# A change to a kernel

A Trainium2 kernel in raw Bass. Each change is traced through the code before it is run; then its result is given, and at the end why.

## The inputs

From the reference program:

~~~python
kernel_name = 'mk_xattn_ffn_d1_seqx_r4_236a9b'
_drawn_inputs = setup_inputs
def setup_inputs(seed: int=0):
    np.random.seed(seed)
    _w = jnp.asarray
    def _rec_inputs():
        import jax
        import jax.numpy as jnp
        _rk = jax.random.key(seed)
        x = -0.0002928 + 1 * jax.random.normal(jax.random.fold_in(_rk, 1), (2, 1024, 256), jnp.float32)
        _lenS = 1024 - jax.random.randint(jax.random.fold_in(_rk, 7), (2,), 0, max(1, 1024 // 4) + 1, jnp.int32)
        _lenS2 = 154 - jax.random.randint(jax.random.fold_in(_rk, 8), (2,), 0, max(1, 154 // 4) + 1, jnp.int32)
        _ctx_1024P = jax.random.normal(jax.random.fold_in(_rk, 11), (2, 16, 256), jnp.float32)
        _ctx_1024c = jax.random.dirichlet(jax.random.fold_in(_rk, 511), 0.3 * jnp.ones((16,), jnp.float32), (2, 154))
        _ctx_1024t = jnp.einsum('bsk,bkd->bsd', _ctx_1024c, _ctx_1024P)
        _ctx_1024t = _ctx_1024t * jax.lax.rsqrt(jnp.mean(jnp.square(_ctx_1024t)) + 1e-12) * 0.953939
        ctx_1024 = 0.000227908 + 0.99994 * (_ctx_1024t + 0.3 * jax.random.normal(jax.random.fold_in(_rk, 611), (2, 154, 256), jnp.float32))
        return (x, ctx_1024)
    x, ctx_1024 = _rec_inputs()
    def _L0_xattn_setup():
        import jax, jax.numpy as jnp
        import numpy as np
        HEADS = 16
        key = jax.random.key(seed)
        ks = jax.random.split(key, 6)
        b, n, m, dim = (2, 512, 128, 256)
        s = dim ** (-0.5)
        return {'x': jax.random.normal(ks[0], (b, n, dim), jnp.float32), 'mem': jax.random.normal(ks[1], (b, m, dim), jnp.float32), 'Wq': jax.random.normal(ks[2], (dim, dim), jnp.float32) * s, 'Wkv': jax.random.normal(ks[3], (dim, 2 * dim), jnp.float32) * s, 'Wout': jax.random.normal(ks[4], (dim, dim), jnp.float32) * s, 'bout': jnp.zeros((dim,), jnp.float32)}
    _L0_xattn_all = _L0_xattn_setup()
    _L0_xattn_in = {k: v for k, v in _L0_xattn_all.items() if k in ('Wq', 'Wkv', 'Wout', 'bout')}
    del _L0_xattn_all
    def _L0_ffn_setup():
        import jax, jax.numpy as jnp
        import numpy as np
        key = jax.random.key(seed)
        k0, k1, k2, k3 = jax.random.split(key, 4)
        B, S, D, F, E = (8, 512, 256, 512, 8)
        x = jax.random.normal(k0, (B, S, D), dtype=jnp.float32)
        Wg = jax.random.normal(k1, (D, E), dtype=jnp.float32) * 0.02
        W1 = jax.random.normal(k2, (E, D, F), dtype=jnp.float32) * 0.02
        W2 = jax.random.normal(k3, (E, F, D), dtype=jnp.float32) * 0.02
        return {'x': x, 'Wg': Wg, 'W1': W1, 'W2': W2}
    _L0_ffn_all = _L0_ffn_setup()
    _L0_ffn_in = {k: v for k, v in _L0_ffn_all.items() if k in ('Wg', 'W1', 'W2')}
    del _L0_ffn_all
    return {'x': x, 'ctx_1024': ctx_1024, 'L0_xattn_Wq': _L0_xattn_in['Wq'], 'L0_xattn_Wkv': _L0_xattn_in['Wkv'], 'L0_xattn_Wout': _L0_xattn_in['Wout'], 'L0_xattn_bout': _L0_xattn_in['bout'], 'L0_ffn_Wg': _L0_ffn_in['Wg'], 'L0_ffn_W1': _L0_ffn_in['W1'], 'L0_ffn_W2': _L0_ffn_in['W2']}
def setup_inputs(seed=0):
    import zlib
    import numpy as np
    out = dict(_drawn_inputs(seed))
    spreads = {'L0_xattn_bout': (0.0, 0.1)}
    factors = {'L0_ffn_Wg': 4.095, 'L0_ffn_W1': 3.907, 'L0_ffn_W2': 3.83}
    for name, (base, spread) in spreads.items():
        noise = np.random.default_rng([zlib.crc32(name.encode()), seed]).standard_normal(out[name].shape)
        drawn = base * np.exp(spread * noise) if base else spread * noise
        out[name] = jnp.asarray(drawn.astype(out[name].dtype))
    for name, factor in factors.items():
        out[name] = (out[name] * factor).astype(out[name].dtype)
    return out
~~~

## The kernel

This version passes the check below. Parts that the changes do not touch are left out, as marked.

~~~python
from contextlib import ExitStack
import concourse.bass as bass
from concourse import mybir
F32 = mybir.dt.float32
BF16 = mybir.dt.bfloat16
I32 = mybir.dt.int32
U32 = mybir.dt.uint32
U16 = mybir.dt.uint16
ALU = mybir.AluOpType
ACT = mybir.ActivationFunctionType
AX = mybir.AxisListType
P = 128
NB = 2
S = 1024
M = 154
D = 256
# ... lines 17 to 25 left out
T = NB * S
TT = T // P
E = 8
F = 512
FT = F // P
CAP = T // E
NS = (T + E * (P - 1)) // P + 1
# ... lines 33 to 42 left out
XW = 2 * D
RING = 4
XRING = 6
NST = 3
NS = -(-NS // RING) * RING
NS_MOST = (T // P + E // 2) // RING * RING
# ... lines 49 to 96 left out
def xattn_ffn(nc, x, ctx, Wq, Wkv, Wout, bout, Wg, W1, W2, out, rows_d, qd, kd, sums_d, recs_d, force_shift=False):
    es = ExitStack()
    with es:
        def sb(name, shape, dt=F32):
            return es.enter_context(nc.sbuf_tensor(name, shape, dt))
        def sem(name):
            return es.enter_context(nc.semaphore(name))
# ... lines 104 to 106 left out
        wts = sb("wts", [P, E * KT * F + E * FT * D])
# ... lines 108 to 110 left out
        v_all = wts[:, E * KT * F + E * FT * D - VN:].rearrange("p (b t n) -> p b t n", b=NB, t=JT)
        E_EARLY = (E * FT * D - VN) // (FT * D)
# ... lines 113 to 149 left out
        flat_t = sb("pbuf", [P, TT * XW])
# ... lines 151 to 170 left out
        before = sb("before", [P, P], BF16)
# ... lines 172 to 192 left out
        ps = es.enter_context(nc.psum_tensor("ps", [P, 4096], F32))
        def bank(i):
            return ps[:, 512 * i:512 * i + 512]
# ... lines 196 to 206 left out
        xs_in = [sem(f"xs_in{i}") for i in range(XRING)]
        sent = [sem(f"sent{i}") for i in range(RING)]
# ... lines 209 to 257 left out
        scaled = sem("scaled")
        pv_upper = sem("pv_upper")
        last_raw = sem("last_raw")
        flip_ready = sem("flip_ready")
        on_done = sem("on_done")
        back_ready = sem("back_ready")
        back_done = sem("back_done")
        wo_ready = sem("wo_ready")
        x1_done = sem("x1_done")
        xn2s_done = sem("xn2s_done")
        refined = sem("refined")
        ve2_done = sem("ve2_done")
        sqrt2_done = sem("sqrt2_done")
        mean_made = sem("mean_made")
        wgc_done = sem("wgc_done")
        woT_done = sem("woT_done")
        extra_done = sem("extra_done")
        lxT_done = sem("lxT_done")
        lx_done = sem("lx_done")
        lsub_done = sem("lsub_done")
        lexp_done = sem("lexp_done")
        probs_done = sem("probs_done")
        pt_ready = sem("pt_ready")
        cand_made = sem("cand_made")
        cmp_made = sem("cmp_made")
        cnt_done = sem("cnt_done")
        acnt_done = sem("acnt_done")
        tot_ready = sem("tot_ready")
        sel_done = sem("sel_done")
        selT_ready = sem("selT_ready")
        ind_done = sem("ind_done")
        tot_there = sem("tot_there")
        tot_done = sem("tot_done")
        n_ready = sem("n_ready")
        route_made = sem("route_made")
        size_done = sem("size_done")
        rank_ready = sem("rank_ready")
        of_tile_done = sem("of_tile_done")
        tile_v_done = sem("tile_v_done")
        row_v_done = sem("row_v_done")
        selT_read = sem("selT_read")
        gint_made = sem("gint_made")
        gate_cut = sem("gate_cut")
        gate_there = sem("gate_there")
        gate_v_done = sem("gate_v_done")
        gates_ready = sem("gates_ready")
        texp_done = sem("texp_done")
        tile_made = sem("tile_made")
        slots_ready = sem("slots_ready")
        idx_done = sem("idx_done")
        index_there = sem("index_there")
        fx_ready = sem("fx_ready")
        fx_done = sem("fx_done")
        fh_ready = sem("fh_ready")
# ... lines 312 to 317 stand in the diff
            q = [[("q", b, m, n0, 512) for n0 in range(0, S, 512)] for m in range(KT)]
            k = [[("k", b, m, a, z - a) for (a, z) in ((0, M), (M, M + 512), (M + 512, J))] for m in range(KT)]
            v = [("v", b, t) for t in range(0, JT, 2)]
            flip = [[("t", b, q4, c) for c in range(KT)] for q4 in range(2)]
            return q, k, v, flip
        q0, k0, v0, flip0 = jobs_of(0)
        q1, k1, v1, flip1 = jobs_of(1)
        JOBS = ([("c", 0), ("c", 1), k0[0][0], k0[1][0]] + flip0[0] + [k1[0][0], k1[1][0],
                q0[0][0], v0[0], k0[0][1], ("s", 0), ("w", 0)] + flip0[1]
                + [v0[1], q0[0][1], k0[0][2], q0[1][0], k0[1][1], v0[2], q0[1][1], ("g", 0), k0[1][2], v0[3]] + flip1[0]
                + [v0[4], ("l", 0), q1[0][0]] + flip1[1]
                + [k1[0][1], ("m", 0), q1[1][0], ("n", 0), q1[0][1], k1[1][1], k1[0][2], v1[0], ("o", 0), q1[1][1], ("l", 1),
                   k1[1][2], v1[1], ("m", 1), v1[2], v1[3], v1[4], ("n", 1), ("o", 1)])
        NBK = 8
        def job_bank(jn):
            return bank((jn - len(JOBS)) % NBK)
        def flipped(b, end):
            q4s = min(end - M - 1, S - 1) // 512 + 1 if end > M else 0
            return 1 + max(i for i, jn in enumerate(TR) if JOBS[jn][1] == b and (JOBS[jn][0] == "c" or JOBS[jn][2] < q4s))
        QK = [n for n, j in enumerate(JOBS) if j[0] in "qk"]
        TR = [n for n, j in enumerate(JOBS) if j[0] in "tc"]
        def pieces_until(b, m):
            return 1 + max(i for i, jn in enumerate(QK) if JOBS[jn][1] == b and JOBS[jn][2] <= m)
        VJ = [n for n, j in enumerate(JOBS) if j[0] == "v"]
        PER_HALF = 5
        PER_B = PER_HALF * KT
        def n2_col(i):
            kind, b, m, n0, w = JOBS[QK[i]]
            return b * PER_B + m * PER_HALF + (n0 // 512 if kind == "q" else S // 512 + (n0 + 512 - M) // 512)
        assert sorted(n2_col(i) for i in range(len(QK))) == list(range(len(QK)))
        def stores(slot, n):
            return len([i for i in range(n) if i % NPIECES == slot])
        work_at = [0]
        def work(n):
            a = mid[:, work_at[0]:work_at[0] + n]
            work_at[0] += n
            assert work_at[0] <= NB * NG * S
            return a
        of_tile = work(TT * NS // 2).bitcast(BF16).rearrange("p (t n) -> p t n", t=TT)
        token_v = work(2 * TT * NS // 2).bitcast(BF16).rearrange("p (t c n) -> p t c n", t=TT, c=2)
        gate_v = work(TT * 3 * NS // 2).bitcast(BF16).rearrange("p (t c n) -> p t c n", t=TT, c=3)
        in_tile = [work(RUN * P // 2).bitcast(BF16).rearrange("p (c i) -> p c i", i=RUN) for _ in range(TT // RUN)]
        xT_sb = [work(D) for _ in range(2)]
        hT_sb = [work(F) for _ in range(2)]
        y_sb = [work(D) for _ in range(RING)]
        xs_sb = [work(XW) for _ in range(XRING)]
        WTILES = list(range(QT)) + [12, 13, 14, 15, 8, 9, 10, 11]
        WBANK = [0, 1, 2, 3, 1, 7, 2, 3] + [1, 7, 2, 3] * 2
        BACK = [0, 6]
        HC = GH * HD
        on_sb = piece_f[:, 0:2 * 5 * HC].rearrange("p (a c) -> p a c", a=2)
        w2c_sb = [flat[:, FT * D * (4 + i):FT * D * (5 + i)] for i in range(2)]
        w1c_sb = [piece_f[:, i * KT * F:(i + 1) * KT * F] for i in range(2)]
# ... lines 371 to 400 left out
        r_exp = rwork(1, NS)
# ... lines 402 to 409 left out
        r_mark = rwork(1, NS)
        r_tilev = rwork(1, TT * NS // 2).bitcast(BF16).rearrange("p (t n) -> p t n", t=TT)
        gate_ps = bank(6)[:, 0:3 * TT].rearrange("p (c t) -> p c t", c=3)
        fcol_n = flat[:, QT * D:QT * D + RUN * P // 2].bitcast(BF16).rearrange("p (c i) -> p c i", i=RUN)
        none_v = flat[:, QT * D + RUN * P // 2:QT * D + RUN * P // 2 + NS].bitcast(BF16)
        r_tx = rwork(2, NS * E)
        lower_e = rwork(2, P // 2).bitcast(BF16)
        ident_2 = rwork(2, P // 2).bitcast(BF16)
        slot_tok = sb("slot_tok", [P, NS], U32)
        slot_gate = sb("slot_gate", [P, NS])
        more = sb("more", [P, 1], I32)
        r_texp = sb("r_texp", [P, NS], I32)
# ... lines 422 to 425 left out
        r_cmp = [flat[:, FT * D * 6 + i * P:FT * D * 6 + (i + 1) * P] for i in range(2 * UPPER)]
# ... lines 427 to 446 left out
        def _(sp):
# ... lines 448 to 489 left out
            def second_weights(es):
                weights(es, FT * D, w2_sb, W2, w2_in, FT)
# ... lines 492 to 558 left out
            for u in range(RING):
                sp.wait_ge(sent[u], 16 * (NS_MOST // RING))
            with sp.If(fl > 0):
                for u in range(RING):
                    sp.wait_ge(sent[u], 16 * (NS // RING))
        @blk.gpsimd
        def _(pool):
# ... lines 566 to 616 left out
            def scale(g):
                b, k, at = g // NG, g % NG // 2, GH * HD * (g % 2)
                pool.wait_ge(v_in, min(g + 4, 2 * NG))
                pool.wait_ge(packed, 16 * GH * (g + 1))
                pool.wait_ge(den_in, 16 * GH * (g + 1))
                if g + 2 < 2 * NG:
                    pool.wait_ge(mask_done, (g + 2) * ((NSTEP - 1) * GH) + (NARROW - 1) * GH)
                for n0 in range(0, S, S // SCALE_CUTS):
                    mine = pk[at:at + GH * HD, b, k, n0:n0 + S // SCALE_CUTS]
                    last = nc.gpsimd.tensor_tensor(mine, mine, den[at:at + GH * HD, n0:n0 + S // SCALE_CUTS], ALU.mult)
                last.then_inc(scaled, 1)
                pool.wait_ge(scaled, g + 1)
            for g in range(2 * NG - 1):
                if g + 2 < 2 * NG:
                    pool.wait_ge(pv_done, (g + 1) * NSTEP + 2)
                    load_v(g % 2, (g + 2) // NG, (g + 2) % NG // 2)
                if g > 0:
                    scale(g - 1)
            scale(2 * NG - 2)
            pool.wait_ge(pv_done, 2 * NG * NSTEP + 2)
            nc.gpsimd.memset(r_one, 1.0).then_inc(route_made, 1)
            nc.gpsimd.memset(r_keep, 1.0).then_inc(route_made, 1)
            nc.gpsimd.memset(r_ind[:, 0:TT], 0.0).then_inc(route_made, 1)
            nc.gpsimd.tensor_tensor(lower_e, before[:, :], prev_e[:, :], ALU.subtract).then_inc(route_made, 1)
            nc.gpsimd.memset(none_v[:, 0:NS], float(T // P)).then_inc(route_made, 1)
            nc.gpsimd.memset(none_v[:, NS:], 0.0).then_inc(route_made, 1)
            nc.gpsimd.tensor_scalar(ident_2, ident_b[:, :], 2.0, None, ALU.mult).then_inc(route_made, 1)
            nc.gpsimd.tensor_scalar(fcol_n, fcol[:, :, None].broadcast_to([P, P, RUN]), -1.0, None, ALU.mult).then_inc(route_made, 1)
            nc.gpsimd.tensor_scalar(r_mark, fcol[:, 0:NS], float(P), TO_TILES, ALU.mult, ALU.add).then_inc(route_made, 1)
            nc.gpsimd.tensor_scalar(r_tilev, fcol[:, 0:TT, None].broadcast_to([P, TT, NS]), float(P), float(T),
                                    ALU.mult, ALU.subtract).then_inc(route_made, 1)
            pool.wait_ge(route_made, 10)
            nc.gpsimd.memset(r_keep.rearrange("p (t e) -> p t e", e=E)[:, :, 0:1], 0.0).then_inc(route_made, 1)
            nc.gpsimd.tensor_scalar(lower_e, lower_e, 1.0 / TT, None, ALU.mult).then_inc(route_made, 1)
            for half in range(2):
                pool.wait_ge(cand_made, 1 + UPPER * half)
                for n, w in enumerate(WEIGHTS[half]):
                    if n + 1 < UPPER:
                        for j in range(1, 3):
                            nc.gpsimd.tensor_scalar(r_cmp[2 * n + j - 1], r_key[half], 1.0 / w, (3 - j) / 4.0, ALU.mult,
                                                    ALU.add).then_inc(cmp_made, 1)
            pool.wait_ge(gint_made, 1)
            gate = r_gint.bitcast(F32)
            nc.gpsimd.tensor_copy(r_gs[:, 0, :], gate).then_inc(gate_cut, 1)
            pool.wait_ge(gate_cut, 1)
            nc.gpsimd.tensor_tensor(r_gate, gate, r_gs[:, 0, :], ALU.subtract).then_inc(gate_cut, 1)
            pool.wait_ge(gate_cut, 2)
            nc.gpsimd.tensor_copy(r_gs[:, 1, :], r_gate).then_inc(gate_cut, 1)
            pool.wait_ge(gate_cut, 3)
            nc.gpsimd.tensor_tensor(r_gs[:, 2, :], r_gate, r_gs[:, 1, :], ALU.subtract).then_inc(gate_cut, 1)
            pool.wait_ge(idx_done, 1)
            pool.wait_ge(rows_sent, 16 * 2 * (TT // 4))
            def take(k):
                pool.sem_inc(index_there, 1)
                pool.indirect_dma_start(xs_sb[k % XRING], None, rows_d[:, :], bass.IndirectOffsetOnAxis(slot_tok[:, k:k + 1], 0),
# ... lines 672 to 686 stand in the diff
            fl = pool.value_load(more[0:1, 0:1], min_val=0, max_val=1)
            with pool.If(fl > 0):
                for k in range(NS_MOST, NS):
                    take(k)
                for k in range(NS_MOST, NS):
                    give(k)
        @blk.scalar
        def _(act):
            def root(c):
                act.wait_ge(ve_done, c + 1)
                nc.scalar.activation(rstd[:, 4 * c:4 * c + 4], ve[:, 4 * c:4 * c + 4], ACT.Sqrt).then_inc(sqrt_done, 1)
            act.wait_ge(ones_made, 1)
            nc.scalar.activation(warm[:, 0:1], ones_b[0:1, 0:1], ACT.Sqrt)
            act.dma_start(ctx_sb[:, :, 0, :], ctx[:, 0:P, :].rearrange("b p d -> p b d")).then_inc(ctx_in, 16)
            act.dma_start(ctx_sb[0:M - P, :, 1, :], ctx[:, P:M, :].rearrange("b p d -> p b d")).then_inc(ctx_in, 16)
            root(0)
            nqk = nt = 0
            part_due = None
            def square(i):
                w = JOBS[QK[i]][4]
                act.wait_ge(hi_done, i + 1)
                if i >= NSQ:
                    act.wait_ge(norm_done, i - NSQ + 1)
                nc.scalar.activation(sq[:, i % NSQ, 0:w], piece[:, i % NPIECES, 0, 0:w], ACT.Square).then_inc(sq_done, 1)
            for jn, job in enumerate(JOBS):
                if job[0] in "nosgm":
                    continue
                act.wait_ge(proj_ready, jn + 1)
                bk, b = job_bank(jn), job[1]
                if job[0] == "t":
                    q4, k = job[2], job[3]
                    nc.scalar.copy(xcT[:, b, k, M + 512 * q4:M + 512 * q4 + 512], bk).then_inc(tr_done, 1)
                    nt += 1
                    if nt == KT:
                        root(1)
                elif job[0] == "w":
                    nc.scalar.copy(woT, bk.rearrange("p (k n) -> p k n", k=KT)).then_inc(woT_done, 1)
                elif job[0] == "l":
                    nc.scalar.copy(lxT, bk[:, 0:S // 4]).then_inc(lxT_done, 1)
                elif job[0] == "c":
                    nc.scalar.copy(xcT[:, b, :, 0:M], bk[:, 0:KT * M].rearrange("p (k n) -> p k n", k=KT)).then_inc(tr_done, 1)
                elif job[0] == "v":
                    nc.scalar.copy(v_all[:, b, job[2]:job[2] + 2, :], bk.rearrange("p (t n) -> p t n", t=2)).then_inc(vcopy_done, 1)
                else:
                    w, sl = job[4], nqk % NPIECES
                    if nqk >= NPIECES:
                        act.wait_ge(qk_out[sl], 16 * (nqk // NPIECES))
                    nc.scalar.copy(piece[:, sl, 0, 0:w], bk[:, 0:w]).then_inc(hi_done, 1)
                if part_due is not None:
                    square(part_due)
                    part_due = None
                if job[0] in "qk":
                    part_due = nqk
# ... lines 740 to 767 left out
            def take_back(n, half):
                act.wait_ge(back_ready, n + 1)
                nc.scalar.copy(pk[GH * HD:P, 1, 1, 512 * half:512 * half + 512],
                               bank(BACK[half])[GH * HD:P, :]).then_inc(back_done, 1)
# ... lines 772 to 784 left out
            act.sem_inc(fx_done, 2)
            act.sem_inc(fg_done, 2)
# ... lines 787 to 817 left out
            def ffn_x(k):
                act.wait_ge(fx_ready, k + 1)
                act.wait_ge(fh_ready, k + 1)
                nc.scalar.copy(xT_sb[k % 2], bank(k % 2)[:, 0:D]).then_inc(fx_done, 1)
            def ffn_h(k):
                act.wait_ge(fh_ready, k + 1 + 2)
                act.wait_ge(fy_ready, k + 1)
                nc.scalar.activation(hT_sb[k % 2], bank(2 + k % 2), ACT.Gelu).then_inc(fg_done, 1)
            def tiles(k0, k1):
# ... lines 827 to 830 left out
                for k in range(k0, k1):
                    ffn_h(k)
                    if k0 < k < k1 - 1:
                        ffn_x(k + 1)
                    if k + 2 < k1:
                        ffn_w(k + 2)
            tiles(0, NS_MOST)
            fl = act.value_load(more[0:1, 0:1], min_val=0, max_val=1)
            with act.If(fl > 0):
                tiles(NS_MOST, NS)
        @blk.tensor
        def _(pe):
            pe.sem_inc(exp_done, NST)
            pe.sem_inc(pv_done, 2)
            pe.sem_inc(fh_ready, 2)
            pe.sem_inc(fy_ready, 2)
# ... lines 847 to 1070 left out
            def wout(n):
                t, b = WTILES[n], WTILES[n] // QT
                at = t % QT * P
                for k in range(KT):
                    last = nc.tensor.matmul(bank(WBANK[n])[:, 0:D + E], pk[:, b, k, at:at + P], wout_sb[:, k, :],
# ... lines 1076 to 1084 left out
            def flip(n, half):
                pe.wait_ge(last_raw, n + 1)
                for i in range(4):
                    at = (4 * half + i) * P
                    last = nc.tensor.transpose(bank(4 + half)[:, i * P:(i + 1) * P], raw[:, at:at + P], ident[:, :])
                last.then_inc(flip_ready, 1)
            def back(n, half):
                pe.wait_ge(on_done, n + 1)
                for i in range(4):
                    last = nc.tensor.transpose(bank(BACK[half])[:, i * P:(i + 1) * P], on_sb[:, half, i * HC:(i + 2) * HC], ident[:, :])
# ... lines 1095 to 1116 left out
            def keep_running(n):
                for _ in range(n):
                    nc.tensor.matmul(bank(4)[:, 0:P], ones_b[:, :], same_e[:, :], start=True, stop=True)
            keep_running(72)
            pe.wait_ge(probs_done, 1)
            nc.tensor.transpose(bank(0)[:, 0:P], r_probs, ident[:, :]).then_inc(pt_ready, 1)
            keep_running(12)
            for i in range(ROUNDS):
                at = bank(1 + i % 2)[:, 0:3]
# ... lines 1126 to 1132 left out
            at = bank(5)[:, 0:1]
            nc.tensor.matmul(at, ones_b[:, :], offset_b[:, 3:4], start=True, stop=False, skip_group_check=True)
            pe.wait_ge(acnt_done, ROUNDS + 1)
            nc.tensor.matmul(at, same_h[:, :], lt_n[:, 0:1], start=False, stop=False, skip_group_check=True)
            pe.wait_ge(cnt_done, ROUNDS + 1)
            nc.tensor.matmul(at, same_h[:, :], eq_n[:, 0:1], start=False, stop=False, skip_group_check=True)
            nc.tensor.matmul(at, prev_e[:, :], eq_n[:, 0:1], start=False, stop=True, skip_group_check=True).then_inc(tot_ready, 1)
            keep_running(9)
            pe.wait_ge(sel_done, 1)
            nc.tensor.matmul(bank(6)[:, 0:P], r_sel, ident_2, start=True, stop=True).then_inc(selT_ready, 1)
            keep_running(18)
            pe.wait_ge(ind_done, 1)
            nc.tensor.matmul(bank(2)[:, 0:P], r_ind[:, TT:], ones_b[:, :], start=True, stop=True).then_inc(tot_there, 1)
            rank = bank(1)[:, 0:TE]
            nc.tensor.matmul(rank, before[:, :], r_ind[:, TT:], start=True, stop=False, skip_group_check=True)
            nc.tensor.matmul(rank, unbefore, r_ind[:, 0:TE], start=False, stop=False, skip_group_check=True)
            pe.wait_ge(tot_done, 1)
            nc.tensor.matmul(bank(0)[:, 0:1], same_s[:, :], r_tot[:, 0:1], start=True, stop=True)
            nc.tensor.matmul(bank(0)[:, E:2 * E], r_tot, same_s[:, 0:TE:TT], start=True, stop=True).then_inc(n_ready, 1)
            nc.tensor.matmul(rank, r_tot, prev_s, start=False, stop=False, skip_group_check=True)
            keep_running(6)
            pe.wait_ge(size_done, 1)
            nc.tensor.matmul(rank, r_size, lower_e, start=False, stop=True, skip_group_check=True).then_inc(rank_ready, 1)
            keep_running(28)
            pe.wait_ge(tile_v_done, 1)
            nc.tensor.matmul(bank(3)[:, 0:2 * NS], ones_b[:, :], none_v, start=True, stop=False, skip_group_check=True)
            pe.wait_ge(row_v_done, 1)
            for t in range(TT):
                pe.wait_ge(tile_made, t // RUN + 1)
                last = nc.tensor.matmul(bank(3)[:, 0:2 * NS], in_tile[t // RUN][:, :, t % RUN],
                                        token_v[:, t, :, :].rearrange("p c n -> p (c n)"), start=False, stop=(t == TT - 1),
                                        skip_group_check=True)
            last.then_inc(slots_ready, 1)
            keep_running(36)
            pe.wait_ge(gate_v_done, 1)
            for t in range(TT):
                last = nc.tensor.matmul(bank(5)[:, 0:3 * NS], in_tile[t // RUN][:, :, t % RUN],
                                        gate_v[:, t, :, :].rearrange("p c n -> p (c n)"), start=(t == 0), stop=(t == TT - 1))
            last.then_inc(gates_ready, 1)
            keep_running(28)
            def ffn_xt(k):
                pe.wait_ge(xs_in[k % XRING], 16 * (k // XRING + 1))
                pe.wait_ge(fx_done, k + 1)
                for kk in range(KT):
                    last = nc.tensor.transpose(bank(k % 2)[:, kk * P:(kk + 1) * P], xs_sb[k % XRING][:, kk * P:(kk + 1) * P],
                                               ident[:, :])
                last.then_inc(fx_ready, 1)
            def ffn_w1(k, chunks=range(FT)):
                pe.wait_ge(fw_done, k + 1)
                pe.wait_ge(fx_done, k + 1 + 2)
                pe.wait_ge(fg_done, k + 1)
                for c in chunks:
                    for kk in range(KT):
                        last = nc.tensor.matmul(bank(2 + k % 2)[:, c * P:(c + 1) * P],
                                                w1c_sb[k % 2][:, kk * F + c * P:kk * F + (c + 1) * P],
# ... lines 1188 to 1201 stand in the diff
                if k0 == 0:
                    keep_running(6)
                ffn_w1(k0, range(FT - 2))
                ffn_xt(k0 + 1)
                ffn_w1(k0, range(FT - 2, FT))
                for k in range(k0, k1):
                    if k + 1 < k1:
# ... lines 1209 to 1215 stand in the diff
                tiles(NS_MOST, NS)
        @blk.vector
        def _(v):
            steps = [0]
            def seq(ins):
                steps[0] += 1
                ins.then_inc(dve_step, 1)
                v.wait_ge(dve_step, steps[0])
            v.sem_inc(fy_done, 2)
            for pa in range(2):
                v.sem_inc(mx_done[pa], 2)
            nc.vector.memset(xcT[:, :, :, J:JP], 0.0).then_inc(pad_done, 1)
            def count(ins):
                steps[0] += 1
                ins.then_inc(dve_step, 1)
            def statistics(t, src):
                seq(nc.vector.bn_stats(stats[:, t, :], src))
                nc.vector.bn_aggr(mv[:, t, :], stats[:, t, :]).then_inc(dve_step, 1)
                steps[0] += 1
            def variances(c, done):
                v.wait_ge(dve_step, steps[0])
                nc.vector.tensor_scalar_add(ve[:, 4 * c:4 * c + 4], mv[:, 4 * c:4 * c + 4, 1], EPS).then_inc(done, 1)
            def refine(c, rooted):
                a, w = rstd[:, 4 * c:4 * c + 4], nt1[:, 4 * c:4 * c + 4]
                v.wait_ge(rooted, c + 1)
                seq(nc.vector.reciprocal(a, a))
                seq(nc.vector.scalar_tensor_tensor(w, a, -0.5, a, ALU.mult, ALU.mult))
                seq(nc.vector.tensor_tensor(w, w, ve[:, 4 * c:4 * c + 4], ALU.mult))
                seq(nc.vector.scalar_tensor_tensor(a, w, 1.5, a, ALU.add, ALU.mult))
            def scale_rows(tiles, src, dst, done):
                for t in tiles:
                    nc.vector.tensor_scalar(dst(t), src(t), mv[:, t, 0:1], rstd[:, t:t + 1],
                                            ALU.subtract, ALU.mult).then_inc(done, 1)
            def normalise(c, rooted, src, dst, done):
                refine(c, rooted)
                scale_rows(range(4 * c, 4 * c + 4), src, dst, done)
            def stats_of(c):
                for t in range(4 * c, 4 * c + 4):
                    if t == 0:
                        v.wait_ge(x_first, 16)
                    elif t in (2, 4, 8, 12):
                        v.wait_ge(x_in[c], 16)
                    nc.vector.bn_stats(stats[:, t, :], xres[:, t, :]).then_inc(dve_step, 1)
                    steps[0] += 1
            def means_of(c):
                v.wait_ge(dve_step, steps[0])
                for t in range(4 * c, 4 * c + 4):
                    nc.vector.bn_aggr(mv[:, t, :], stats[:, t, :]).then_inc(dve_step, 1)
                    steps[0] += 1
                variances(c, ve_done)
            def stats_in(c):
                stats_of(c)
                means_of(c)
# ... lines 1269 to 1312 left out
            def order_constants():
                indices(None, 0)
                seq(nc.vector.tensor_scalar(before[:, :], fcol[:, :], frow[:, 0:1], None, ALU.is_gt))
                seq(nc.vector.tensor_tensor(prev_e[:, :], before[:, :], same_e[:, :], ALU.mult))
# ... lines 1317 to 1324 left out
            def count_constants():
                seq(nc.vector.tensor_scalar(same_h[:, :], same_e[:, :], -0.5, None, ALU.mult))
                seq(nc.vector.tensor_scalar(unbefore, before[:, :], -1.0, None, ALU.mult))
# ... lines 1328 to 1336 left out
            def count_over(b):
# ... lines 1338 to 1342 left out
                seq(nc.vector.tensor_tensor(bnd[:, 2 * KT:3 * KT], peaks[:, :, 0], peaks[:, :, 1], ALU.mult))
                nc.vector.tensor_scalar(bnd[:, 3 * KT:4 * KT], bnd[:, 2 * KT:3 * KT], limit, 0.0, ALU.is_gt, ALU.add,
# ... lines 1345 to 1349 left out
            def centre_gates():
# ... lines 1351 to 1353 left out
                nc.vector.tensor_tensor(wgc[:, :, 0:E], wg_sb[:, :, :], job_bank(jn)[:, None, 0:E].broadcast_to([P, KT, E]),
                                        ALU.add).then_inc(wgc_done, 1)
            def fold_gates():
# ... lines 1357 to 1360 left out
                seq(nc.vector.tensor_tensor(std1, ve[:, :], rstd[:, :], ALU.mult))
            def first_logits(b):
# ... lines 1363 to 1366 left out
                seq(nc.vector.tensor_tensor(mine.rearrange("p (c i) e -> p c i e", i=2),
                                            job_bank(jn)[:, 0:2 * P].rearrange("p (i c e) -> p c i e", i=2, c=4)[:, :, :, 0:E],
                                            std1[:, b * QT:(b + 1) * QT].rearrange("p (c i) -> p c i", i=2)[:, :, :, None]
                                            .broadcast_to([P, 4, 2, E]), ALU.mult))
                nc.vector.tensor_tensor(mine, mine, bw[:, None, :].broadcast_to([P, QT, E]), ALU.add).then_inc(lx_done, 1)
            def add_bias(n):
                if n == 0:
                    v.wait_ge(bias_in, 16)
                nc.vector.tensor_tensor(xres[:, 2 * n:2 * n + 2, :], xres[:, 2 * n:2 * n + 2, :],
                                        bias[:, None, :].broadcast_to([P, 2, D]), ALU.add).then_inc(biased, 1)
# ... lines 1377 to 1442 left out
            def masks(g0):
# ... lines 1444 to 1446 left out
                for s in range(1, NSTEP):
# ... lines 1448 to 1455 left out
                    for r in range(GH):
                        v.wait_ge(exp_done, (g0 * NSTEP + s) * GH + r + 1 + NST)
                        for (t, q0, c0) in STEPS[s]:
                            if t == SHORT:
                                if r == GH - 1:
                                    a = pbuf[:, s % 2, r, c0:c0 + SHORT_KEYS]
                                    last = nc.vector.scalar_tensor_tensor(a, a, 3.0e38, seen_short[:, 0:SHORT_KEYS], ALU.min, ALU.mult)
# ... lines 1463 to 1468 left out
                            last = nc.vector.scalar_tensor_tensor(a, a, 3.0e38, seen[:, off:off + w], ALU.min, ALU.mult)
# ... lines 1470 to 1491 left out
            def x1_row(n):
                t = WTILES[n]
                v.wait_ge(wo_ready, n + 1)
                nc.vector.tensor_tensor(xe[:, t, :], xe[:, t, :], bank(WBANK[n])[:, 0:D + E], ALU.add).then_inc(x1_done, 1)
# ... lines 1496 to 1516 left out
            def divide(n, half):
                v.wait_ge(flip_ready, n + 1)
                src = bank(4 + half).rearrange("p (g c) -> p g c", c=VC)
                seq(nc.vector.reciprocal(rec[:, half, :], src[:, :, HD]))
                nc.vector.tensor_tensor(on_sb[:, half, HC:].rearrange("p (g d) -> p g d", d=HD), src[:, :, 0:HD],
                                        rec[:, half, :, None].broadcast_to([P, 4 * GH, HD]), ALU.mult).then_inc(on_done, 1)
# ... lines 1523 to 1559 left out
            seq(nc.vector.scalar_tensor_tensor(nt1[:, :], rstd[:, :], -0.5, rstd[:, :], ALU.mult, ALU.mult))
            seq(nc.vector.tensor_tensor(nt1[:, :], nt1[:, :], ve[:, :], ALU.mult))
            seq(nc.vector.scalar_tensor_tensor(rstd[:, :], nt1[:, :], 1.5, rstd[:, :], ALU.add, ALU.mult))
            nc.vector.tensor_tensor(pr, pr, rstd[:, :, None].broadcast_to([P, TT, E]), ALU.mult).then_inc(lsub_done, 1)
            nc.vector.scalar_tensor_tensor(shift2[:, :], mv[:, :, 0], -1.0, rstd[:, :], ALU.mult, ALU.mult).then_inc(refined, 1)
# ... lines 1565 to 1567 left out
            nc.vector.scalar_tensor_tensor(pr, pr, 0.5, r_max[:, :, None].broadcast_to([P, TT, E]),
                                           ALU.mult, ALU.mult).then_inc(probs_done, 1)
            v.wait_ge(pt_ready, 1)
            bits = bank(0)[:, 0:P].bitcast(I32)
            seq(nc.vector.tensor_scalar(r_int, bits, LOW, None, ALU.logical_shift_right))
            nc.vector.tensor_scalar(r_key[0], r_int, 0.5, None, ALU.add).then_inc(cand_made, 1)
            v.wait_ge(cand_made, 1)
            i = 0
            for half, weights in enumerate(WEIGHTS):
                if half == 1:
                    nc.vector.scalar_tensor_tensor(r_key[1], r_key[0], cand[:, :], r_low, ALU.subtract, ALU.add).then_inc(cand_made, 1)
                    v.wait_ge(cand_made, i + 1)
                for n, w in enumerate(weights):
                    for j in range(1, 3):
                        if n == 0:
                            last = nc.vector.tensor_scalar(r_junk[j], r_key[half], j * w, 0.0, ALU.is_ge, ALU.add,
                                                           accum_out=cnt_d[:, j - 1:j])
                        else:
                            v.wait_ge(cmp_made, 2 * (i - 1 - half) + j)
                            last = nc.vector.tensor_scalar(r_junk[j], r_cmp[2 * (n - 1) + j - 1], cand[:, :], 0.0, ALU.is_ge, ALU.add,
                                                           accum_out=cnt_d[:, j - 1:j])
                    last.then_inc(cnt_done, 1)
                    if i == 0:
                        seq(nc.vector.tensor_scalar(r_int, bits, (1 << LOW) - 1, None, ALU.bitwise_and))
                        seq(nc.vector.tensor_scalar(r_low, r_int, 0.5 / (1 << LOW), 0.25 + 0.25 / (1 << LOW), ALU.mult, ALU.add))
                    if n:
                        count(nc.vector.tensor_scalar(nxt[:, :], cand[:, :], 4.0, -2.25, ALU.mult, ALU.add))
# ... lines 1595 to 1597 left out
                    moved = nc.vector.tensor_scalar(ndig[:, :], bank(1 + i % 2)[:, 0:3], float(CAP) - 0.5, nxt[:, :] if n else 0.75,
                                                    ALU.is_ge, ALU.add, accum_out=cand[:, :])
# ... lines 1600 to 1607 left out
            nc.vector.tensor_scalar(r_eq, r_cmp[2 * (ROUNDS - UPPER) - 1], cand[:, :], 0.0, ALU.is_equal, ALU.add,
                                    accum_out=eq_n[:, 0:1]).then_inc(cnt_done, 1)
            v.wait_ge(cnt_done, ROUNDS + 1)
            seq(nc.vector.tensor_tensor_scan(r_scan, r_one, r_eq, 0.0, ALU.mult, ALU.add))
            v.wait_ge(acnt_done, ROUNDS + 1)
            seq(nc.vector.scalar_tensor_tensor(r_order, r_side, APART, r_scan, ALU.mult, ALU.add))
            v.wait_ge(tot_ready, ROUNDS + 1)
            nc.vector.tensor_scalar(r_sel, r_order, bank(5)[:, 0:1], float(CAP), ALU.add, ALU.is_le).then_inc(sel_done, 1)
            v.wait_ge(selT_ready, 1)
            held3 = r_held.rearrange("p (t e) -> p t e", e=E)
            peak3 = r_peak.rearrange("p (t e) -> p t e", e=E)
            t3 = r_tmp.rearrange("p (e t) -> p t e", e=E)
            nc.vector.tensor_tensor(held3.bitcast(I32), bank(6)[:, 0:P].rearrange("p (e t) -> p t e", e=E).bitcast(I32), pr.bitcast(I32),
                                    ALU.bitwise_or).then_inc(selT_read, 1)
            v.wait_ge(selT_read, 1)
            seq(nc.vector.tensor_tensor_scan(r_peak, r_keep, r_held, 0.0, ALU.mult, ALU.max))
            nc.vector.tensor_tensor(r_ind3[:, 1:, :], peak3.rearrange("p t e -> p e t"),
                                    peak3[:, :, E - 1:E].rearrange("p t e -> p e t").broadcast_to([P, E, TT]), ALU.is_equal).then_inc(ind_done, 1)
            v.wait_ge(ind_done, 1)
            count(nc.vector.tensor_tensor(r_hot, r_ind[:, TT:], r_ind[:, 0:TE], ALU.subtract))
            v.wait_ge(tot_there, 1)
            nc.vector.tensor_copy(r_tot, bank(2)[:, 0:P]).then_inc(tot_done, 1)
            v.wait_ge(tot_done, 1)
            nc.vector.tensor_scalar(r_gint, peak3[:, :, E - 1].bitcast(I32), (1 << 30) - 1, None, ALU.bitwise_and).then_inc(gint_made, 1)
            v.wait_ge(n_ready, 1)
            seq(nc.vector.tensor_scalar(r_base, bank(0)[:, 0:1], P / 2 - 0.5, TO_TILES, ALU.add, ALU.add))
            nc.vector.tensor_scalar(r_size, zeros_b[:, :], r_base, TO_TILES, ALU.add, ALU.subtract).then_inc(size_done, 1)
            v.wait_ge(size_done, 1)
            count(nc.vector.tensor_scalar(r_nt, bank(0)[:, E:2 * E], P / 2 - 0.5, TO_TILES, ALU.add, ALU.add))
            v.wait_ge(rank_ready, 1)
            seq(nc.vector.tensor_tensor(r_tmp, bank(1)[:, 0:TE], r_hot, ALU.mult))
            seq(nc.vector.reduce_sum(r_pos, t3, AX.X))
            seq(nc.vector.tensor_scalar(r_up, r_pos, -(P / 2 - 0.5), TO_TILES, ALU.add, ALU.add))
            nc.vector.tensor_tensor(of_tile, r_up[:, :, None].broadcast_to([P, TT, NS]), r_mark[:, None, :].broadcast_to([P, TT, NS]),
                                    ALU.is_equal).then_inc(of_tile_done, 1)
            seq(nc.vector.scalar_tensor_tensor(r_lo, r_up, TO_TILES, r_pos, ALU.subtract, ALU.subtract))
            v.wait_ge(of_tile_done, 1)
            nc.vector.tensor_tensor(token_v[:, :, 0, :], of_tile, r_tilev, ALU.mult).then_inc(tile_v_done, 1)
            for i in range(TT // RUN):
                nc.vector.tensor_tensor(in_tile[i], fcol_n, r_lo[:, None, RUN * i:RUN * (i + 1)].broadcast_to([P, P, RUN]),
                                        ALU.is_equal).then_inc(tile_made, 1)
            seq(nc.vector.tensor_scalar(r_nt, r_nt, TO_TILES, 1.0 / P, ALU.subtract, ALU.mult))
            count(nc.vector.tensor_tensor_scan(r_end, r_one[:, 0:E], r_nt, 0.0, ALU.mult, ALU.add))
            v.wait_ge(slots_ready, 1)
            with nc.allow_low_precision(reason="sums of two whole numbers, at most 2 * T"):
                nc.vector.tensor_reduce(slot_tok[:, :], bank(3)[:, 0:2 * NS].rearrange("p (c n) -> p n c", c=2), AX.X,
                                        ALU.add).then_inc(idx_done, 1)
            v.wait_ge(dve_step, steps[0])
            tx = r_tx.rearrange("p (j e) -> p j e", e=E)
            seq(nc.vector.tensor_tensor(tx, r_end[:, None, :].broadcast_to([P, NS, E]),
                                        fcol[:, 0:NS, None].broadcast_to([P, NS, E]), ALU.is_le))
            seq(nc.vector.reduce_sum(r_exp, tx, AX.X))
            nc.vector.tensor_scalar(r_texp[:, :], r_exp, float(E - 1), None, ALU.min).then_inc(texp_done, 1)
            nc.vector.tensor_scalar(more[:, :], r_end[:, E - 1:E], float(NS_MOST), None, ALU.is_gt).then_inc(texp_done, 1)
            v.wait_ge(gate_there, 1)
            nc.vector.tensor_tensor(gate_v, of_tile[:, :, None, :].broadcast_to([P, TT, 3, NS]),
                                    gate_ps.rearrange("p c t -> p t c")[:, :, :, None].broadcast_to([P, TT, 3, NS]), ALU.mult).then_inc(gate_v_done, 1)
            v.wait_ge(gates_ready, 1)
            seq(nc.vector.tensor_scalar(slot_gate[:, :], bank(5)[:, 0:NS], 2.0, None, ALU.mult))
# ... lines 1667 to 1679 stand in the diff
                nc.vector.tensor_copy(w2c_sb[k % 2], w2_sb[:, bass.ds(e * (FT * D), FT * D)]).then_inc(fv_done, 1)
            def tiles(k0, k1):
# ... lines 1682 to 1688 stand in the diff
            v.wait_ge(rows_sent, 16 * 2 * (TT // 4))
            v.wait_ge(texp_done, 2)
            tiles(0, NS_MOST)
            v.wait_ge(texp_done, 2)
            fl = v.value_load(more[0:1, 0:1], min_val=0, max_val=1)
            with v.If(fl > 0):
                tiles(NS_MOST, NS)
_INS = ["x", "ctx_1024", "L0_xattn_Wq", "L0_xattn_Wkv", "L0_xattn_Wout", "L0_xattn_bout",
        "L0_ffn_Wg", "L0_ffn_W1", "L0_ffn_W2"]
_OUTS = [((NB, S, D), "float32")]
_SCRATCH = [("token_rows", (T, XW), F32),
            ("q_cut", (NB, KT, 3, P, S), BF16),
            ("k_cut", (NB, KT, 3, P, J), BF16),
            ("sums", (NB * NG, GH, S), F32),
            ("reciprocals", (NB * NG, GH, S), F32)]
def kernel(**inputs):
    import numpy as _np
    import concourse.bacc as _bacc
    from concourse.bass_utils import run_bass_kernel_spmd as _run
    nc = _bacc.Bacc("TRN2", target_bir_lowering=False, num_devices=1)
    arrays, args = {}, []
    for name in _INS:
        a = _np.ascontiguousarray(inputs[name])
        arrays[f"in_{name}"] = a
        args.append(nc.dram_tensor(f"in_{name}", a.shape, mybir.dt.from_np(a.dtype), kind="ExternalInput").ap())
    for i, (shape, dtype) in enumerate(_OUTS):
        args.append(nc.dram_tensor(f"out_{i}", shape, mybir.dt.from_np(_np.dtype(dtype)), kind="ExternalOutput").ap())
    for name, shape, dtype in _SCRATCH:
        args.append(nc.dram_tensor(name, shape, dtype, kind="Internal").ap())
    xattn_ffn(nc, *args)
    r = _run(nc, [arrays], core_ids=[0])
    return r.results[0]["out_0"]
~~~

## The check

Each version is built for the chip and then run in the instruction-level simulator with its race detector on. The run must end, and the outputs must be finite and agree with the reference within bounds. A version can fail by a data race, a semaphore race, a deadlock, NaN or inf, wrong values, a read of memory that it has not written, or a refusal by the build. The simulator fills memory that was never written with NaN and refuses most reads of bytes that still belong to an earlier tile.

## Change 1, to the kernel above

~~~diff
--- before.py
+++ after.py
@@ -312,6 +312,8 @@
         fg_done = sem("fg_done")
         fw_done = sem("fw_done")
         fv_done = sem("fv_done")
+        fy_first = sem("fy_first")
+        y_first = sem("y_first")
         fy_ready = sem("fy_ready")
         fy_done = sem("fy_done")
         def jobs_of(b):
@@ -672,15 +674,17 @@
                                         bounds_check=T - 1, oob_is_err=False).then_inc(xs_in[k % XRING], 16)
             out_rows = out.rearrange("b s d -> (b s) d")
             def give(k):
+                pool.sem_inc(index_there, 1)
+                if k in (NS_MOST - 1, NS - 1):
+                    pool.wait_ge(y_first, 1 if k == NS_MOST - 1 else 2)
                 pool.wait_ge(fy_done, k + 1 + 2)
-                pool.sem_inc(index_there, 1)
                 pool.indirect_dma_start(out_rows, bass.IndirectOffsetOnAxis(slot_tok[:, k:k + 1], 0), y_sb[k % RING], None,
                                         bounds_check=T - 1, oob_is_err=False).then_inc(sent[k % RING], 16)
             for k in range(XRING):
                 take(k)
             for k in range(NS_MOST):
-                pool.wait_ge(fy_done, k + 1 + 2)
                 if k + XRING < NS_MOST:
+                    pool.wait_ge(fy_done, k + 1 + 2)
                     take(k + XRING)
                 give(k)
             pool.wait_ge(texp_done, 2)
@@ -1188,14 +1192,16 @@
                                                 xT_sb[k % 2][:, kk * P:(kk + 1) * P], start=(kk == 0), stop=(kk == KT - 1))
                 if c == FT - 1:
                     last.then_inc(fh_ready, 1)
-            def ffn_w2(k):
+            def ffn_w2(k, cuts=1):
                 pe.wait_ge(fv_done, k + 1)
                 pe.wait_ge(fg_done, k + 1 + 2)
                 pe.wait_ge(fy_done, k + 1)
-                for kk in range(FT):
-                    last = nc.tensor.matmul(bank(6 + k % 2)[:, 0:D], hT_sb[k % 2][:, kk * P:(kk + 1) * P],
-                                            w2c_sb[k % 2][:, kk * D:(kk + 1) * D], start=(kk == 0), stop=(kk == FT - 1))
-                last.then_inc(fy_ready, 1)
+                w = D // cuts
+                for a in range(0, D, w):
+                    for kk in range(FT):
+                        last = nc.tensor.matmul(bank(4 if a else 6 + k % 2)[:, 0:w], hT_sb[k % 2][:, kk * P:(kk + 1) * P],
+                                                w2c_sb[k % 2][:, kk * D + a:kk * D + a + w], start=(kk == 0), stop=(kk == FT - 1))
+                    last.then_inc(fy_ready if a + w == D else fy_first, 1)
             pe.wait_ge(texp_done, 2)
             def tiles(k0, k1):
                 ffn_xt(k0)
@@ -1209,7 +1215,7 @@
                         ffn_w1(k + 1)
                     if k + 2 < k1:
                         ffn_xt(k + 2)
-                    ffn_w2(k)
+                    ffn_w2(k, 2 if k == k1 - 1 else 1)
             tiles(0, NS_MOST)
             fl = pe.value_load(more[0:1, 0:1], min_val=0, max_val=1)
             with pe.If(fl > 0):
@@ -1667,13 +1673,19 @@
             for part in range(1, 3):
                 seq(nc.vector.scalar_tensor_tensor(slot_gate[:, :], bank(5)[:, part * NS:(part + 1) * NS], 2.0, slot_gate[:, :],
                                                    ALU.mult, ALU.add))
-            def ffn_y(k):
-                v.wait_ge(fy_ready, k + 1 + 2)
+            def ffn_y(k, lasts=0):
+                a = 0
                 v.wait_ge(xs_in[k % XRING], 16 * (k // XRING + 1))
                 if k >= RING:
                     v.wait_ge(sent[k % RING], 16 * (k // RING))
-                nc.vector.scalar_tensor_tensor(y_sb[k % RING], bank(6 + k % 2)[:, 0:D], slot_gate[:, k:k + 1],
-                                               xs_sb[k % XRING][:, D:XW], ALU.mult, ALU.add).then_inc(fy_done, 1)
+                if lasts:
+                    a = D // 2
+                    v.wait_ge(fy_first, lasts)
+                    nc.vector.scalar_tensor_tensor(y_sb[k % RING][:, 0:a], bank(6 + k % 2)[:, 0:a], slot_gate[:, k:k + 1],
+                                                   xs_sb[k % XRING][:, D:D + a], ALU.mult, ALU.add).then_inc(y_first, 1)
+                v.wait_ge(fy_ready, k + 1 + 2)
+                nc.vector.scalar_tensor_tensor(y_sb[k % RING][:, a:], bank(4 if a else 6 + k % 2)[:, 0:D - a], slot_gate[:, k:k + 1],
+                                               xs_sb[k % XRING][:, D + a:XW], ALU.mult, ALU.add).then_inc(fy_done, 1)
             def ffn_v(k):
                 e = v.value_load(r_texp[0:1, k:k + 1], min_val=0, max_val=E - 1)
                 v.wait_ge(fy_ready, k + 1)
@@ -1682,7 +1694,7 @@
                 for k in range(k0, k0 + 2):
                     ffn_v(k)
                 for k in range(k0, k1):
-                    ffn_y(k)
+                    ffn_y(k, 0 if k < k1 - 1 else 1 if k1 == NS_MOST else 2)
                     if k + 2 < k1:
                         ffn_v(k + 2)
             v.wait_ge(w2_in, 16 * E)
~~~

### Trace

1. The diff, in order.
 - (a) Two new semaphores, `fy_first` and `y_first`.
 - (b) Pool `give`: `sem_inc(index_there)` moves ahead of the `fy_done` wait, and slots `NS_MOST - 1` and `NS - 1` also wait on `y_first`.
 - (c) Pool main loop: the `fy_done` wait runs only when a `take` follows.
 - (d) PE `ffn_w2(k, cuts)`: with two cuts, columns 0:128 go to bank 6 + k%2 and columns 128:256 to bank 4.
 - (e) PE `tiles`: the last slot uses two cuts.
 - (f) Vector `ffn_y(k, lasts)`: the waits are reordered, and the last slot becomes two instructions.
 - (g) Vector `tiles`: passes `lasts` 1 or 2.

2. Constants. T = 2*1024 = 2048, TT = 16, E = 8, CAP = 256. The first NS is (2048 + 8*127)//128 + 1 = 23 + 1 = 24, and rounding to RING = 4 leaves 24. NS_MOST = (16 + 4)//4*4 = 20. The split slots are therefore k = 19 and, only inside the overflow `If`, k = 23. PE uses `k == k1 - 1`, Vector uses `k < k1 - 1` with `1 if k1 == NS_MOST else 2`, and Pool uses `k in (NS_MOST - 1, NS - 1)`. All three choose 19 and 23.

3. Columns written by (d). With cuts=1, w = 256, the only trip is a = 0, the bank is 6 + k%2, and `a + w == D` gives `fy_ready`. This equals the old body. With cuts=2, w = 128. At a = 0 the weights are `w2c_sb[.., kk*256 : kk*256+128]`, the output is bank 7 columns 0:128 for k = 19, and the increment goes to `fy_first`. At a = 128 the weights are `kk*256+128 : kk*256+256`, the output is bank 4 columns 0:128, and the increment goes to `fy_ready`. Each group has its own `start=(kk == 0)` and `stop=(kk == FT - 1)`, and the groups run one after the other in different banks. Neither `start` can therefore clear the other group's accumulation bits.

4. Columns read by (f). For `lasts`, a = 128. The first instruction reads bank 7 0:128 and `xs_sb[.., 256:384]` and writes y 0:128. The second reads `bank(4)[:, 0:128]` and `xs_sb[.., 384:512]` and writes y 128:256. Widths agree at 128. For an ordinary slot a = 0, so `bank(4 if a else 6 + k % 2)[:, 0:256]`, `y_sb[..][:, 0:]` and `xs_sb[.., 256:512]` are the old operands. Each instruction has one PSUM tensor, one SBUF tensor and a pointer scalar; the Trainium skill's PSUM page allows VectorE one PSUM tensor input.

5. Is bank 4 free at k = 19? In the feed-forward stage the printed lines use banks 0 and 1 for `ffn_xt`, 2 and 3 for `ffn_w1`, and 6 and 7 for `ffn_w2`. Bank 5 holds the gates. Bank 4 is written by `keep_running`, on PE itself, whose last call is `if k0 == 0: keep_running(6)` before slot 0's `ffn_w1`. Those groups close with `stop=True`. The earlier Vector read in `divide` precedes `on_done`, and later `keep_running` calls already write the bank. At k = 19 no other engine reads bank 4 in printed code. The bank is free.

6. Does Vector read bank 7 while PE writes it? The first half waits `fy_first` >= 1, set by the last matmul into bank 7. PE then writes bank 4, a different bank, so the overlap is legal by the collision rule. The second half waits `fy_ready` >= 22: a preset of 2 plus w2(0)..w2(19) reaches 22 exactly when the bank 4 group ends.

7. Reuse after slot 19, if the overflow runs. w2(20) writes bank 6 after `fy_done` >= 21, which with the preset of 2 means y(18). w2(21) writes bank 7 after `fy_done` >= 22, which is y(19)'s second instruction. Does that cover y(19)'s first half, which read bank 7 and signals only `y_first`? The second instruction is later on the same engine, and the Trainium skill describes the Vector queue as strict FIFO with each next operation starting only once the pipe has emptied. (The exposed case there is an unsynchronised read after write, which does not occur here: the halves touch disjoint y columns.) The first read is over before the second instruction completes. Bank 4's next write at k = 23 waits `fy_done` >= 24, y(21), well after y(19).

8. hT and w2 buffers at the split slot. `ffn_h(21)` waits `fy_ready` >= 22, reached only after the second group of w2(19), so hT_sb[1] is not overwritten between the halves. `ffn_v(21)` waits `fy_ready` >= 22 likewise. Because `fy_first` is not counted in `fy_ready`, no count shifts by one.

9. Deadlock around k = 19. PE w2(19) needs `fv_done` >= 20, `fg_done` >= 22 and `fy_done` >= 20, that is y(17). None depends on y(19). Vector y(19) needs `xs_in[1]` >= 64 (slots 1, 7, 13, 19) and `sent[3]` >= 64 (gives 3, 7, 11, 15). Pool reaches give(15) after y(15), and take(19) happened in trip 13. Then come `fy_first` and `fy_ready` from PE. Pool give(19) needs `y_first` >= 1 and `fy_done` >= 22. No cycle.

10. Reordered waits on ordinary slots: `xs_in` and `sent` now precede `fy_ready`. At k = 4, `sent[0]` >= 16 needs give(0), which needs y(0). At k = 10, `sent[2]` >= 32 needs give(6), preceded by take(12), which waits `fy_done` >= 9, y(6). Every such requirement lies behind y(k), so moving a wait earlier in Vector's stream cannot close a cycle. `sent[k % RING]` cannot run ahead either, as give(k) follows y(k).

11. Pool's conditional wait. Trips 0 to 13 still wait before `take(k + 6)`: trip 13 waits `fy_done` >= 16, y(13), before refilling xs slot 1. Trips 14 to 19 take nothing, and `give` itself waits `fy_done`. Overflow takes 20 to 23 refill slots 2 to 5 after give(19), hence after y(19). No ring slot is refilled early.

12. The moved `sem_inc(index_there)`. The total and order of increments are unchanged. Any waiter on `index_there` is in left-out lines. What it stands before, `slot_tok`, is ready since `pool.wait_ge(idx_done, 1)`, long before any give. y_sb's readiness comes from the waits, which now sit directly before the DMA, as they do for `load_v` after `pv_done`. The DMA issues only after both waits.

13. Semaphore meaning. `y_first` rises to 1 at y(19) and to 2 only at y(23); `fy_first` does the same on PE. Each has one incrementing engine, so a wait of 1 or 2 is met by one definite increment. With the `If` not taken, nobody waits for 2. `give(19)` waits for both halves explicitly, so the DMA of y_sb[3] reads finished bytes. Two more semaphores count against the 256 on the core, of which some are reserved; the total is not fully printed, but the visible listing leaves room.

14. Weighing. No fault was found in data, order or counts. The riskiest access is the read of bank 7 by the half signalled only through `y_first`, against w2(21). It is closed by `pe.wait_ge(fy_done, k + 1)` together with Vector order, and it arises only in the overflow branch. The new bank 4 is closed by `fy_ready` and by its idleness. Remaining doubt lies in left-out lines and the semaphore total. The forecast is a pass.

Verdict before the run: it passes the check (chance of passing: 91 in 100).

### Result

The version passed the check. It also gave the right result on a Trainium2 chip.

## Why change 1 passed

A near version failed with a data race:

~~~text
PsumBankConflict: PSUM bank conflict (core 0): DVE READ(ps) and the earlier PE WRITE(ps) both use PSUM bank 7, partitions 0-31, and nothing orders them: the earlier instruction is PE instruction #3503 and engine DVE is only synchronized with PE instructions through #3499.
Prior Instruction I-8156 :  PE Matmult out=[dt.float32@ps_set+3712:[[4096, 128], [1, 128]]] in=[dt.float32@pbuf_set+6016:[[8192, 128], [1, 128]], dt.float32@mid_set+3584:[[8192, 128], [1, 128]]] start_tensor_calc=False stop_tensor_calc=True tile_size=(128, 128) tile_position=(0, 0)  update:S[fy_ready]++1
[cut]
~~~

From that version to this one:

~~~diff
--- before.py
+++ after.py
@@ -1200,5 +1200,5 @@
                 for a in range(0, D, w):
                     for kk in range(FT):
-                        last = nc.tensor.matmul(bank(6 + k % 2)[:, a:a + w], hT_sb[k % 2][:, kk * P:(kk + 1) * P],
+                        last = nc.tensor.matmul(bank(4 if a else 6 + k % 2)[:, 0:w], hT_sb[k % 2][:, kk * P:(kk + 1) * P],
                                                 w2c_sb[k % 2][:, kk * D + a:kk * D + a + w], start=(kk == 0), stop=(kk == FT - 1))
                     last.then_inc(fy_ready if a + w == D else fy_first, 1)
@@ -1685,5 +1685,5 @@
                                                    xs_sb[k % XRING][:, D:D + a], ALU.mult, ALU.add).then_inc(y_first, 1)
                 v.wait_ge(fy_ready, k + 1 + 2)
-                nc.vector.scalar_tensor_tensor(y_sb[k % RING][:, a:], bank(6 + k % 2)[:, a:D], slot_gate[:, k:k + 1],
+                nc.vector.scalar_tensor_tensor(y_sb[k % RING][:, a:], bank(4 if a else 6 + k % 2)[:, 0:D - a], slot_gate[:, k:k + 1],
                                                xs_sb[k % XRING][:, D + a:XW], ALU.mult, ALU.add).then_inc(fy_done, 1)
             def ffn_v(k):
~~~

The easiest place to break is the overlap the change creates: Vector evacuates the first half of slot 19 while PE still multiplies the second. Of PE's signals for slot 19's output, the first `scalar_tensor_tensor` waits only on `fy_first`, so nothing orders it against the four matmuls that follow.

`bank(4 if a else 6 + k % 2)` keeps this right. For k = 19 the first half fills bank 7 and the second bank 4. Bank 4 is idle by then: in the printed code its last earlier user is `keep_running`, on PE itself. The read of bank 4 comes after `v.wait_ge(fy_ready, k + 1 + 2)`.

The near version put both halves in `bank(6 + k % 2)[:, a:a + w]`. Its message names a PE write at ps+3712, which is bank 7 (3584) plus 128: the second half, updating `fy_ready`. Vector was synchronized through #3499, and the conflicting write is #3503, four matmuls later, as `fy_first` followed by four `kk` steps gives. The Vector read is likely the first half's.

The deciding rule is in the message and in the Trainium skill's page on PSUM: two engines must be ordered per bank and quadrant, even at disjoint columns. Separate banks remove the pair.

The trace in hindsight. The forecast was right. Step 6 decided it: after `fy_first`, PE writes "a different bank", which is exactly what separates this version from the near one. Step 5 supplied the other half, that bank 4 is idle.

Step 7 is false in "each next operation starting only once the pipe has emptied": the skill's Vector page adds that a next operation that is not held starts earlier. The order of the two reads there rests on the strict FIFO queue alone.

Step 12 left waiters on `index_there` to left-out lines and likened the waits to `load_v`, whose body is left out. Step 13 guessed the semaphore total; the successful build settles it. Whether the run took the overflow branch with slot 23 is not shown.

To carry over. When a matmul output is split so that Vector reads one half while PE computes the next, check that the halves lie in different PSUM banks, since disjoint columns of one bank still conflict, and that the borrowed bank has no other live user.
